# A change to a kernel

A Trainium2 kernel in Tile for eight cores. Each change is traced through the code before it is run; then its result is given, and at the end why.

## The inputs

From the reference program:

~~~python
kernel_name = 'mk_adaln_d1_jaxref_r8_d33931'
~~~

The reference program's inputs, by name, type and shape, before any split over the cores:

~~~text
L0_attn_x: bfloat16 [2, 1024, 256]
L0_attn_weight_qkv: bfloat16 [3072, 256]
L0_attn_weight_proj: bfloat16 [256, 2048]
L0_ffn_SU_ug: bfloat16 [256]
L0_ffn_SU_dp: bfloat16 [1024]
L0_ffn_Wscale_ug: bfloat16 [2048]
L0_ffn_Wscale_dp: bfloat16 [256]
L0_ffn_W_up: bfloat16 [1024, 256]
L0_ffn_W_gate: bfloat16 [1024, 256]
L0_ffn_W_down: bfloat16 [256, 1024]
L0_c: bfloat16 [2, 256]
L0_wmod: bfloat16 [256, 1536]
~~~

## The kernel

This version passes the check below.

~~~python
import contextlib
import numpy as np
import ml_dtypes
import concourse.bass as bass
from concourse import mybir
BF = mybir.dt.bfloat16
F32 = mybir.dt.float32
ALU = mybir.AluOpType
ACTF = mybir.ActivationFunctionType
G8 = [list(range(8))]
XB = 1
SCALE = 1.0 / float(np.sqrt(128.0))
def input_shard_spec():
    all8 = ("core_a", "core_b", "hbm")
    grp = ("core_b", "hbm")
    return {
        "L0_attn_x": ("core_a", None, None),
        "L0_c": ("core_a", None),
        "L0_attn_weight_qkv": (grp, None),
        "L0_attn_weight_proj": (None, grp),
        "L0_ffn_W_up": (all8, None),
        "L0_ffn_W_gate": (all8, None),
        "L0_ffn_W_down": (all8, None),
    }
def _hadamard(n):
    h = np.ones((1, 1), np.float32)
    while h.shape[0] < n:
        h = np.block([[h, h], [h, -h]])
    return h
def _consts():
    had = _hadamard(128)
    k = np.arange(128)
    mask = np.where(k[None, :] >= k[:, None], 3.0e38, 0.0).astype(np.float32)
    sel = np.zeros((128, 4, 128), np.float32)
    for r in range(8):
        for p in range(16):
            for blk in range(4):
                sel[r * 16 + p, blk, (blk * 16 + p) * 2 + r // 4] = 1.0
    return np.concatenate([mask, had, -had, sel.reshape(128, 512)], axis=1).astype(ml_dtypes.bfloat16)
def kernel(tc, ins, outs):
    nc = tc.nc
    out = outs[0]
    iddram = nc.inline_tensor(np.eye(128, dtype=np.float32).astype(ml_dtypes.bfloat16), name="kident")
    cdram = nc.inline_tensor(_consts(), name="kconsts")
    with contextlib.ExitStack() as es:
        cp = es.enter_context(tc.tile_pool(name="const", bufs=1))
        wk = es.enter_context(tc.tile_pool(name="work", bufs=2))
        wo = es.enter_context(tc.tile_pool(name="wo", bufs=3))
        ep = es.enter_context(tc.tile_pool(name="ep", bufs=1))
        pp = es.enter_context(tc.tile_pool(name="pp", bufs=6))
        psS = es.enter_context(tc.psum_pool(name="psS", bufs=2))
        psO = es.enter_context(tc.psum_pool(name="psO", bufs=4))
        psM = es.enter_context(tc.psum_pool(name="psM", bufs=2))
        ms = contextlib.ExitStack()
        ms.enter_context(tc.manual_schedule())
        def mps(name="m", dt=F32, w=512):
            return psM.tile([128, w], dt, name=name, tag="m")
        def sps(name="s", dt=F32, w=512):
            return psS.tile([128, w], dt, name=name, tag="s")
        def ops(name="o", dt=F32, w=258):
            return psO.tile([128, w], dt, name=name, tag="o")
        xt = cp.tile([128, 8, 256], BF, name="xt")
        xr = ins["L0_attn_x"][0].rearrange("(t p) f -> p t f", p=128)
        cc2 = cp.tile([128, 2], BF, name="cc2")
        ident = cp.tile([128, 128], BF, name="ident")
        wm = cp.tile([128, 2, 1536], BF, name="wm")
        wmr = ins["L0_wmod"].rearrange("(t p) f -> p t f", p=128)
        wq = cp.tile([128, 6, 256], BF, name="wq")
        kc = cp.tile([128, 896], BF, name="kc")
        mask = kc[:, 0:128]
        had = kc[:, 128:256]
        nhad = kc[:, 256:384]
        sel = kc[:, 384:896].rearrange("p (b t) -> p b t", b=4)
        rows = cp.tile([14, 128], BF, name="rows")
        wug = cp.tile([128, 2, 256], BF, name="wug")
        wdn = cp.tile([32, 1024], BF, name="wdn")
        wp = cp.tile([128, 2, 512], BF, name="wp")
        nc.sync.dma_start(out=xt[:, 0:2, :], in_=xr[:, 0:2, :])
        nc.sync.dma_start(out=cc2[:], in_=ins["L0_c"][0].rearrange("(t p) -> p t", p=128))
        nc.sync.dma_start(out=xt[:, 2:4, :], in_=xr[:, 2:4, :])
        nc.sync.dma_start(out=ident[:], in_=iddram[:, :])
        nc.sync.dma_start(out=wq[:], in_=ins["L0_attn_weight_qkv"].rearrange("(t p) f -> p t f", p=128))
        nc.sync.dma_start(out=wm[:, :, 0:512], in_=wmr[:, :, 0:512])
        nc.sync.dma_start(out=xt[:, 4:8, :], in_=xr[:, 4:8, :])
        nc.sync.dma_start(out=kc[:], in_=cdram[:, :])
        nc.sync.dma_start(out=wm[:, :, 512:1536], in_=wmr[:, :, 512:1536])
        nc.sync.dma_start(out=rows[0:8, :], in_=ins["L0_ffn_SU_dp"].rearrange("(t f) -> t f", f=128))
        nc.sync.dma_start(out=rows[8:10, :], in_=ins["L0_ffn_SU_ug"].rearrange("(t f) -> t f", f=128))
        nc.sync.dma_start(out=rows[10:12, :], in_=ins["L0_ffn_Wscale_dp"].rearrange("(t f) -> t f", f=128))
        pid = nc.sync.partition_id()
        ws = ins["L0_ffn_Wscale_ug"].rearrange("(u t f) -> u t f", u=2, f=128)
        nc.sync.dma_start(out=rows[12:14, :], in_=ws[:, bass.ds(pid, 1), :].rearrange("u t f -> (u t) f"))
        nc.sync.dma_start(out=wp[:], in_=ins["L0_attn_weight_proj"].rearrange("(t p) f -> p t f", p=128))
        nc.sync.dma_start(out=wug[:, 0, :], in_=ins["L0_ffn_W_up"][:, :])
        nc.sync.dma_start(out=wug[:, 1, :], in_=ins["L0_ffn_W_gate"][:, :])
        nc.sync.dma_start(out=wdn[:], in_=ins["L0_ffn_W_down"][:, :])
        wrm = cp.tile([128, 512], BF, name="wrm")
        nc.vector.memset(wrm[:], 0.0)
        tl = cp.tile([128, 1], F32, name="tl")
        nc.scalar.activation(tl[:], wrm[:, 0:1], ACTF.Tanh)
        vS = cp.tile([128, 8, 130], BF, name="vS")
        nc.vector.memset(vS[:, :, 128:130], 1.0)
        wps = mps("warm")
        def warm(n, w=512):
            for _ in range(n):
                nc.tensor.matmul(wps[:, 0:w], lhsT=wrm[:, 0:128], rhs=wrm[:, 0:w], start=True, stop=True)
        warm(9)
        stats = cp.tile([128, 8, 6], F32, name="stats")
        mv = cp.tile([128, 8, 2], F32, name="mv")
        rstd = cp.tile([128, 8], F32, name="rstd")
        ve = cp.tile([128, 8], F32, name="ve")
        nhalf = cp.tile([128, 8], F32, name="nhalf")
        nc.gpsimd.memset(nhalf[:], -0.5)
        nmr = cp.tile([128, 8], F32, name="nmr")
        xn = cp.tile([128, 8, 256], BF, name="xn")
        hT = cp.tile([128, 2, 1024], BF, name="hT")
        qT = cp.tile([128, 8, 4, 128], BF, name="qT")
        kT = cp.tile([128, 1024], BF, name="kT")
        wqT = cp.tile([128, 2, 768], BF, name="wqT")
        modT = cp.tile([128, 12], F32, name="modT")
        g1a = cp.tile([128, 2], F32, name="g1a")
        def ln_stats(j, n=2):
            for t in range(2 * j, 2 * j + n):
                nc.vector.bn_stats(stats[:, t, :], xt[:, t, :])
            for t in range(2 * j, 2 * j + n):
                nc.vector.bn_aggr(mv[:, t, :], stats[:, t, :])
            s = slice(2 * j, 2 * j + n)
            nc.vector.tensor_scalar(ve[:, s], mv[:, s, 1], 1e-5, None, ALU.add)
            nc.gpsimd.tensor_tensor(rstd[:, s], ve[:, s], nhalf[:, s], ALU.pow)
        def norm_dve(t):
            nc.vector.tensor_scalar(xn[:, t, :], xt[:, t, :], mv[:, t, 0:1], rstd[:, t:t + 1], ALU.subtract, ALU.mult)
        def norm_act(t):
            nc.vector.scalar_tensor_tensor(nmr[:, t:t + 1], mv[:, t, 0:1], -1.0, rstd[:, t:t + 1], ALU.mult, ALU.mult)
            nc.scalar.activation(xn[:, t, :], xt[:, t, :], ACTF.Identity, scale=rstd[:, t:t + 1], bias=nmr[:, t:t + 1])
        def ln_transpose(j):
            p0 = ops("xT", BF, 256)
            p1 = ops("xT", BF, 256)
            for u in range(2):
                for f, ps in ((0, p0), (1, p1)):
                    nc.tensor.transpose(ps[:, u * 128:u * 128 + 128], xn[:, 2 * j + u, f * 128:f * 128 + 128], ident[:])
            nc.scalar.activation(hT[:, 0, j * 256:j * 256 + 256], p0[:], ACTF.Identity, scale=g1a[:, 0:1], bias=modT[:, 0:1])
            nc.vector.tensor_scalar(hT[:, 1, j * 256:j * 256 + 256], p1[:], g1a[:, 1:2], modT[:, 1:2], ALU.mult, ALU.add)
        def k_half(hf):
            tok = slice(hf * 512, hf * 512 + 512)
            ps = ops("k", F32, 512)
            for t in range(2):
                nc.tensor.matmul(ps[:], lhsT=wqT[:, t, 512:640], rhs=hT[:, t, tok], start=(t == 0), stop=(t == 1))
            nc.scalar.copy(kT[:, tok], ps[:])
        def q_half(hf, h):
            tok = slice(hf * 512, hf * 512 + 512)
            ps = ops("q", F32, 512)
            for t in range(2):
                nc.tensor.matmul(ps[:], lhsT=wqT[:, t, h * 128:h * 128 + 128], rhs=hT[:, t, tok], start=(t == 0), stop=(t == 1))
            dst = qT[:, 4 * hf:4 * hf + 4, h, :]
            src = ps[:].rearrange("p (b q) -> p b q", b=4)
            if hf == 0 or h != 3:
                nc.scalar.copy(dst, src)
            else:
                nc.vector.tensor_copy(dst, src)
        def v_half(hf):
            ps = ops("v", F32, 512)
            for m in range(4):
                for t in range(2):
                    nc.tensor.matmul(ps[:, m * 128:m * 128 + 128], lhsT=hT[:, t, hf * 512 + m * 128:hf * 512 + m * 128 + 128], rhs=wqT[:, t, 640:768], start=(t == 0), stop=(t == 1))
            nc.vector.tensor_copy(vS[:, 4 * hf:4 * hf + 4, 0:128], ps[:].rearrange("p (m d) -> p m d", m=4))
        ln_stats(0)
        ch = cp.tile([128, 2], F32, name="ch")
        nc.vector.tensor_scalar(ch[:], cc2[:], 0.5, None, ALU.mult)
        th = cp.tile([128, 2], F32, name="th")
        nc.scalar.activation(th[:], cc2[:], ACTF.Tanh, scale=0.5)
        scT = cp.tile([128, 2], BF, name="scT")
        nc.vector.scalar_tensor_tensor(scT[:], th[:], 1.0, ch[:], ALU.add, ALU.mult)
        ps = mps("mod1")
        ln_stats(1)
        pws = []
        for t in range(2):
            pw = sps("wt", BF, 768)
            for m in range(6):
                nc.tensor.transpose(pw[:, m * 128:m * 128 + 128], wq[:, m, t * 128:t * 128 + 128], ident[:])
            pws.append(pw)
        norm_act(1)
        norm_dve(0)
        nc.scalar.copy(wqT[:, 0, :], pws[0][:])
        for o in range(4):
            for t in range(2):
                nc.tensor.matmul(ps[:, o:o + 1], lhsT=wm[:, t, o * 128:o * 128 + 128], rhs=scT[:, t:t + 1], start=(t == 0), stop=(t == 1))
        norm_dve(2)
        norm_dve(3)
        nc.vector.tensor_scalar(g1a[:], ps[:, 2:4], 1.0, None, ALU.add)
        nc.vector.tensor_copy(modT[:, 0:4], ps[:, 0:4])
        nc.vector.tensor_copy(wqT[:, 1, :], pws[1][:])
        ln_transpose(0)
        warm(1)
        ln_transpose(1)
        warm(1)
        ln_stats(2)
        ln_stats(3)
        for t in range(4, 8):
            norm_dve(t)
        k_half(0)
        q_half(0, 0)
        q_half(0, 1)
        q_half(0, 2)
        q_half(0, 3)
        v_half(0)
        vec = cp.tile([128, 14], F32, name="vec")
        def t_vec():
            ps = mps("vt", BF, 16)
            nc.tensor.transpose(ps[:, 0:14], rows[:], ident[0:14, 0:14])
            nc.vector.tensor_copy(vec[:], ps[:, 0:14])
        def clamp_gate(dst, src, tmp):
            nc.gpsimd.tensor_scalar(tmp, src, 0.0, 2.0, ALU.is_ge, ALU.mult)
            nc.gpsimd.tensor_scalar(tmp, tmp, -1.0, None, ALU.add)
            nc.gpsimd.tensor_tensor(dst, src, tmp, ALU.mult)
            nc.gpsimd.tensor_scalar(dst, dst, 0.25, None, ALU.max)
            nc.gpsimd.tensor_tensor(dst, dst, tmp, ALU.mult)
        def diag(dst, col):
            nc.gpsimd.tensor_tensor(dst, ident[:], col.broadcast_to([128, 128]), ALU.mult)
        gate = cp.tile([128, 12], F32, name="gate")
        gtmp = cp.tile([128, 12], F32, name="gtmp")
        dga = cp.tile([128, 2, 128], BF, name="dga")
        pay = cp.tile([128, 784], BF, name="pay")
        nc.vector.memset(pay[:, 780:784], 0.0)
        def t_mod():
            ps = mps("mod2")
            for o in range(4, 12):
                for t in range(2):
                    nc.tensor.matmul(ps[:, o:o + 1], lhsT=wm[:, t, o * 128:o * 128 + 128], rhs=scT[:, t:t + 1], start=(t == 0), stop=(t == 1))
            nc.vector.tensor_copy(modT[:, 4:12], ps[:, 4:12])
            clamp_gate(gate[:, 4:12], modT[:, 4:12], gtmp[:, 4:12])
            for t in range(2):
                diag(dga[:, t, :], gate[:, 4 + t:5 + t])
        def t_payx():
            gw = wk.tile([128, 6], F32, name="gw")
            nc.gpsimd.tensor_scalar(gw[:, 0:2], modT[:, 8:10], 1.0, None, ALU.add)
            nc.gpsimd.tensor_copy(gw[:, 2:4], modT[:, 6:8])
            nc.gpsimd.tensor_tensor(gw[:, 4:6], gate[:, 10:12], vec[:, 10:12], ALU.mult)
            nc.gpsimd.tensor_copy(pay[:, 768:774], gw[:])
            nc.gpsimd.tensor_tensor(pay[:, 774:780], gw[:], pay[:, 768:774], ALU.subtract)
        wpT = cp.tile([128, 4, 256], BF, name="wpT")
        def t_wp(pr):
            ps = mps("wpt")
            for h in range(2):
                for t in range(2):
                    nc.tensor.matmul(ps[:, h * 256 + t * 128:h * 256 + t * 128 + 128], lhsT=wp[:, t, (2 * pr + h) * 128:(2 * pr + h) * 128 + 128], rhs=dga[:, t, :], start=True, stop=True)
            nc.scalar.copy(wpT[:, 2 * pr:2 * pr + 2, :], ps[:].rearrange("p (h f) -> p h f", h=2))
        dg = cp.tile([128, 2, 128], BF, name="dg")
        wt1 = cp.tile([128, 2, 256], BF, name="wt1")
        wd1 = cp.tile([128, 256], BF, name="wd1")
        bt = [cp.tile([128, 8, 32], F32, name="bt%d" % s) for s in range(4)]
        wall = cp.tile([128, 8, 784], BF, name="wall")
        def t_dg():
            for u in range(2):
                diag(dg[:, u, :], vec[:, 12 + u:13 + u])
        def t_wt1():
            ps = mps("wt1p")
            for t in range(2):
                for u in range(2):
                    nc.tensor.matmul(ps[:, t * 256 + u * 128:t * 256 + u * 128 + 128], lhsT=wug[:, u, t * 128:t * 128 + 128], rhs=dg[:, u, :], start=True, stop=True)
            nc.scalar.copy(wt1[:], ps[:].rearrange("p (t f) -> p t f", t=2))
        def t_wdt():
            ps = mps("wdt", BF, 256)
            for b in range(8):
                nc.tensor.transpose(ps[:, b * 32:b * 32 + 32], wdn[:, b * 128:b * 128 + 128], ident[0:32, 0:32])
            nc.vector.tensor_copy(wd1[:], ps[:])
        def t_wh():
            ps = mps("wh")
            for a in range(2):
                for t in range(2):
                    nc.tensor.matmul(ps[:, a * 256:a * 256 + 256], lhsT=(nhad if a == 1 and t == 1 else had), rhs=wt1[:, t, :], start=(t == 0), stop=(t == 1))
            for a in range(2):
                nc.vector.tensor_scalar(pay[:, a * 256:a * 256 + 256], ps[:, a * 256:a * 256 + 256], vec[:, 8 + a:9 + a], 1.0 / 16.0, ALU.mult, ALU.mult)
        def t_wdh():
            ps = mps("wdh", F32, 256)
            nc.tensor.matmul(ps[:], lhsT=had, rhs=wd1[:], start=True, stop=True)
            nc.vector.tensor_scalar(bt[0][:].rearrange("p b o -> p (b o)"), ps[:], 1.0 / 32.0, None, ALU.mult)
            for s in range(3):
                src = bt[s][:].rearrange("p (a c d) o -> p c a (d o)", c=2, d=1 << s)
                dst = bt[s + 1][:].rearrange("p (a c d) o -> p c a (d o)", c=2, d=1 << s)
                nc.gpsimd.tensor_tensor(dst[:, 0], src[:, 0], src[:, 1], ALU.add)
                nc.gpsimd.tensor_tensor(dst[:, 1], src[:, 0], src[:, 1], ALU.subtract)
            nc.gpsimd.tensor_tensor(pay[:, 512:768].rearrange("p (b o) -> p b o", b=8), bt[3][:], vec[:, 0:8].unsqueeze(2).broadcast_to([128, 8, 32]), ALU.mult)
        def exch(dst, src, **pat):
            with tc.collective(replica_groups=G8, shared_outs=[dst], sems=1) as cc:
                (recv,) = cc.sems
                inc = cc.remote_dma_broadcast_einops(dst, src, remote_sem=recv, **pat)
                cc.wait_inc(recv, inc, acquire=[dst])
        def send_part(cc, sem, c):
            return cc.remote_dma_broadcast_einops(rec[c][:], part[c][:].rearrange("p b f -> p (b f)"), remote_sem=sem, rearrange="R (p S) f -> S (R p) f")
        def exch_part(c):
            with tc.collective(replica_groups=G8, shared_outs=[rec[c][:]], sems=1) as cc:
                (recv,) = cc.sems
                inc = send_part(cc, recv, c)
                cc.wait_inc(recv, inc, acquire=[rec[c][:]])
        def t_wgather():
            exch(wall[:], pay[:], repeat="R p f -> S p R f")
        GB = cp.tile([128, 256], F32, name="GB")
        gcol = cp.tile([128, 4, 64, 2], BF, name="gcol")
        mx = cp.tile([128, 2, 4], F32, name="mx")
        def t_gcol():
            nc.vector.tensor_tensor(mx[:], wall[:, 0:8:4, 768:772], wall[:, 0:8:4, 774:778], ALU.add)
            for b in range(2):
                for hl in range(2):
                    nc.gpsimd.tensor_copy(gcol[:, 2 * hl:2 * hl + 2, :, b], wall[:, 4 * b, 772 + 6 * hl:774 + 6 * hl].unsqueeze(2).broadcast_to([128, 2, 64]))
        def t_GB():
            ps = ops("gb", F32, 256)
            for t in range(2):
                for hl in range(2):
                    nc.tensor.matmul(ps[:, t * 128:t * 128 + 128], lhsT=gcol[:, 2 * hl + t].rearrange("p q b -> p (q b)"), rhs=ident[:], start=(hl == 0), stop=(hl == 1))
            nc.scalar.copy(GB[:], ps[:])
        rl = cp.tile([128, 8, 4], F32, name="rl")
        SPLIT = [(0, 4), (4, XB), (4 + XB, 3 - XB), (7, 1)]
        part = [cp.tile([128, w, 256], BF, name="part%d" % c) for c, (_, w) in enumerate(SPLIT)]
        rec = [cp.tile([128, w * 256], BF, name="rec%d" % c) for c, (_, w) in enumerate(SPLIT)]
        home = {b0 + j: (c, j) for c, (b0, w) in enumerate(SPLIT) for j in range(w)}
        def pdst(i):
            c, j = home[i]
            return part[c][:, j, :]
        def rsrc(i):
            c, j = home[i]
            return rec[c][:, j * 256:j * 256 + 256]
        order = [3, 0, 1, 4, 2, 5, 6, 7]
        units = []
        for i in order:
            ks = list(range(i))
            ks.insert((i + 1) // 2, i)
            for n, k in enumerate(ks):
                units.append((i, k, n == 0, n == len(ks) - 1))
        P = {}
        O = {}
        def emit_qk(u):
            i, k, first, last = units[u]
            s = sps()
            nc.tensor.matmul(s[:], lhsT=kT[:, k * 128:k * 128 + 128], rhs=qT[:, i].rearrange("p h q -> p (h q)"), start=True, stop=True)
            p = pp.tile([128, 4, 128], BF, name="p", tag="p")
            if u == len(units) - 1:
                for j in range(2):
                    nc.scalar.activation(p[:, 2 * j:2 * j + 2].rearrange("p h q -> p (h q)"), s[:, j * 256:j * 256 + 256], ACTF.Exp, scale=SCALE)
            else:
                nc.scalar.activation(p[:].rearrange("p h q -> p (h q)"), s[:], ACTF.Exp, scale=SCALE)
            if k == i:
                nc.vector.tensor_tensor(p[:], p[:], mask.unsqueeze(1).broadcast_to([128, 4, 128]), ALU.min)
            P[u] = p
        def emit_pv(u):
            i, k, first, last = units[u]
            if first:
                O[i] = [ops(), ops()]
            p = P.pop(u)
            for h in range(4):
                o = O[i][h // 2]
                nc.tensor.matmul(o[:, (h % 2) * 129:(h % 2) * 129 + 129], lhsT=p[:, h, :], rhs=vS[:, k, 0:129], start=(first and h % 2 == 0), stop=(last and h % 2 == 1), skip_group_check=True)
            if last:
                on = wo.tile([128, 4, 128], BF, name="on", tag="on")
                def rec_l(j):
                    ov = O[i][j][:].rearrange("p (h d) -> p h d", h=2)
                    nc.vector.reciprocal(rl[:, i, 2 * j:2 * j + 2], ov[:, :, 128])
                late = u == len(units) - 1
                rec_l(0)
                if not late:
                    rec_l(1)
                for j in range(2):
                    if late and j == 1:
                        rec_l(1)
                    ov = O[i][j][:].rearrange("p (h d) -> p h d", h=2)
                    nc.vector.tensor_tensor(on[:, 2 * j:2 * j + 2, :], ov[:, :, 0:128], rl[:, i, 2 * j:2 * j + 2].unsqueeze(2).broadcast_to([128, 2, 128]), ALU.mult)
                return on
        def emit_tr(i, on):
            pt = mps("oT", BF)
            for h in range(4):
                nc.tensor.transpose(pt[:, h * 128:h * 128 + 128], on[:, h, :], ident[:])
            ot = wk.tile([128, 4, 128], BF, name="ot", tag="ot")
            nc.vector.tensor_copy(ot[:].rearrange("p h q -> p (h q)"), pt[:])
            return ot
        def proj_mm(i, ot):
            pj = mps("pj", F32, 256)
            for h in range(4):
                nc.tensor.matmul(pj[:], lhsT=ot[:, h, :], rhs=wpT[:, h, :], start=(h == 0), stop=(h == 3))
            return pj
        def proj_out(i, pj):
            nc.vector.scalar_tensor_tensor(pdst(i), xt[:, i, :], 0.25, pj[:], ALU.mult, ALU.add)
        def emit_proj(i, ot):
            proj_out(i, proj_mm(i, ot))
        def finish_last(i, on, between):
            ots = []
            for j in range(2):
                pt = (mps if j == 0 else ops)("oT", BF, 256)
                for h in range(2):
                    nc.tensor.transpose(pt[:, h * 128:h * 128 + 128], on[:, 2 * j + h, :], ident[:])
                ot = wk.tile([128, 2, 128], BF, name="otl", tag="otl")
                nc.vector.tensor_copy(ot[:].rearrange("p h q -> p (h q)"), pt[:])
                ots.append(ot)
                if j == 0:
                    between()
            pj = ops("pj", F32, 256)
            for h in range(4):
                nc.tensor.matmul(pj[:], lhsT=ots[h // 2][:, h % 2, :], rhs=wpT[:, h, :], start=(h == 0), stop=(h == 3))
            nc.vector.scalar_tensor_tensor(pdst(i), xt[:, i, :], 0.25, pj[:], ALU.mult, ALU.add)
        okc = cp.tile([128, 2, 32], F32, name="okc")
        okb = cp.tile([128, 1], BF, name="okb")
        onec = cp.tile([128, 128], BF, name="onec")
        nc.gpsimd.memset(onec[:], 1.0)
        badf = cp.tile([128, 1], BF, name="badf")
        def check_sums():
            rlv = rl[:].rearrange("p b h -> p (b h)")
            nc.gpsimd.tensor_scalar(okc[:, 0], rlv, 1e-20, None, ALU.is_ge)
            nc.gpsimd.tensor_scalar(okc[:, 1], rlv, 1e20, None, ALU.is_le)
            nc.gpsimd.tensor_tensor(okc[:, 0], okc[:, 0], okc[:, 1], ALU.mult)
            for w in (16, 8, 4, 2):
                nc.gpsimd.tensor_tensor(okc[:, 0, 0:w], okc[:, 0, 0:w], okc[:, 0, w:2 * w], ALU.add)
            nc.gpsimd.tensor_tensor(okb[:], okc[:, 0, 0:1], okc[:, 0, 1:2], ALU.add)
        def count_bad():
            pc = ops("cnt", F32, 2)
            nc.tensor.matmul(pc[:, 0:1], lhsT=onec[:], rhs=okb[:], start=True, stop=True)
            nc.vector.tensor_scalar(badf[:], pc[:, 0:1], 4095.5, None, ALU.is_lt)
        def put_flag(yo):
            nc.gpsimd.tensor_copy(yo[:, 256:258], badf[:].broadcast_to([128, 2]))
        class Tok:
            def __init__(self, tag, blocks):
                self.tag, self.blocks = tag, blocks
                self.m = 32 * len(blocks)
            def t(self, name, shape, dt):
                return wk.tile(shape, dt, name=name + self.tag, tag=name + self.tag)
            def sel(self, px):
                self.sel_mm(px)
                self.stats()
                self.rstd()
            def sel_mm(self, px):
                m = self.m
                for j, blk in enumerate(self.blocks):
                    nc.tensor.matmul(px, lhsT=sel[:, j, 0:m], rhs=rsrc(blk), start=(j == 0), stop=(j == len(self.blocks) - 1))
                self.px = px
            def stats(self):
                self.st = self.t("st", [self.m, 6], F32)
                nc.vector.bn_stats(self.st[:], self.px)
            def rstd(self):
                m = self.m
                m2 = self.t("m2", [m, 4], F32)
                nc.vector.bn_aggr(m2[:, 0:2], self.st[:])
                nc.vector.tensor_scalar(m2[:, 3:4], m2[:, 1:2], 1e-5, None, ALU.add)
                nc.gpsimd.tensor_tensor(m2[:, 2:3], m2[:, 3:4], nhalf[0:m, 0:1], ALU.pow)
                self.m2 = m2
            def norm(self):
                self.xc = self.t("xc", [self.m, 256], BF)
                nc.vector.tensor_scalar(self.xc[:], self.px, self.m2[:, 0:1], None, ALU.subtract)
            def scale_diag(self):
                self.rd = self.t("rd", [self.m, self.m], BF)
                nc.vector.tensor_scalar(self.rd[:], ident[0:self.m, 0:self.m], self.m2[:, 2:3], None, ALU.mult)
            def copy_x1(self):
                self.x1 = self.t("x1", [self.m, 256], F32)
                nc.scalar.copy(self.x1[:], self.px)
            def tr_mm(self, pts):
                for t in range(2):
                    nc.tensor.matmul(pts[t], lhsT=self.xc[:, t * 128:t * 128 + 128], rhs=self.rd[:], start=True, stop=True)
            def down(self, lhs, n):
                if n == 0:
                    self.py = ops("py", F32, 256)
                    self.yo = self.t("yo", [self.m, 258], BF)
                for k in (2 * n, 2 * n + 1):
                    nc.tensor.matmul(self.py[0:self.m, :].rearrange("p (r o) -> p r o", r=8), lhsT=lhs(k), rhs=wall[:, :, 512 + k * 32:544 + k * 32], start=(k == 0), stop=(k == 7))
            def fin(self, between=None):
                y1 = self.t("y1", [self.m, 256], F32)
                nc.vector.tensor_tensor(y1[:], self.py[0:self.m, :], GB[0:self.m, :], ALU.mult)
                if between is not None:
                    between()
                nc.vector.tensor_tensor(self.yo[:, 0:256], y1[:], self.x1[:], ALU.add)
            def gather(self, flag=False, split=1):
                yo, n = self.yo, self.m // split
                w = 258 if flag else 256
                ev = ep.tile([128, 8, w], BF, name="ev" + self.tag, tag="ev" + self.tag)
                H = [slice(q, q + n) for q in range(0, self.m, n)]
                with tc.collective(replica_groups=G8, shared_outs=[ev[:]], sems=split) as cc:
                    incs = [cc.remote_dma_broadcast_einops(ev[h, :, :], yo[h, 0:w], remote_sem=sem, repeat="R p f -> S p R f") for h, sem in zip(H, cc.sems)]
                    for h, sem, inc in zip(H, cc.sems, incs):
                        cc.wait_inc(sem, inc, acquire=[ev[h, :, :]])
                for h in H:
                    t0 = self.blocks[0] * 128 + h.start * 4
                    if flag:
                        for b in range(2):
                            dst = out[b, t0:t0 + n * 4, :].rearrange("(q r) f -> q r f", r=8)
                            nc.sync.dma_start(out=dst, in_=ev[h.start + b:h.stop:2, :, 0:256])
                    else:
                        dst = out[:, t0:t0 + n * 4, :].rearrange("b (q r) f -> q b (r f)", r=8)
                        nc.sync.dma_start(out=dst, in_=ev[h, :, :].rearrange("p r f -> p (r f)"))
                return ev
        class Ffn:
            def __init__(self, tag, N):
                self.tag, self.N = tag, N
                self.h2 = wk.tile([128, 2, N], BF, name="h2" + tag, tag="h2" + tag)
                self.gT = wk.tile([128, 8, N], BF, name="gT" + tag, tag="gT" + tag)
            def tr_out(self, pts, spread):
                for t in range(2):
                    for b in range(2):
                        wx = mx[:, b, :]
                        src = pts[t].rearrange("p (q b) -> p b q", b=2)[:, b, :]
                        dst = self.h2[:, t, :].rearrange("p (q b) -> p b q", b=2)[:, b, :]
                        if t == 0 or not spread:
                            nc.scalar.activation(dst, src, ACTF.Identity, scale=wx[:, t:t + 1], bias=wx[:, 2 + t:3 + t])
                        else:
                            nc.vector.tensor_scalar(dst, src, wx[:, t:t + 1], wx[:, 2 + t:3 + t], ALU.mult, ALU.add)
            def _ug(self, dst, n, off):
                N = self.N
                for r in range(2):
                    for t in range(2):
                        nc.tensor.matmul(dst[:, r * N:r * N + N], lhsT=wall[:, 2 * n + r, t * 256 + off:t * 256 + off + 128], rhs=self.h2[:, t, :], start=(t == 0), stop=(t == 1))
            def gate(self, n):
                pg = sps("pg", F32, 2 * self.N)
                self._ug(pg, n, 128)
                self.sg = wo.tile([128, 2 * self.N], F32, name="sg" + self.tag, tag="sg" + self.tag)
                nc.scalar.activation(self.sg[:], pg[:], ACTF.Silu)
            def up(self, n):
                pu = ops("pu", F32, 2 * self.N)
                self._ug(pu, n, 0)
                nc.vector.tensor_tensor(self.gT[:, 2 * n:2 * n + 2, :].rearrange("p r q -> p (r q)"), self.sg[:], pu[:], ALU.mult)
            def cols(self, c0, n):
                return lambda k: self.gT[:, k, c0:c0 + n]
        NX = 32 * XB
        NA, NB = 128 + NX, 128 - NX
        def toks():
            return Tok("A", [0, 1, 2, 3]), Tok("X", list(range(4, 4 + XB))), Tok("B", list(range(4 + XB, 8)))
        TA, TX, TB = toks()
        fa, fb = Ffn("a", NA), Ffn("b", NB)
        sh = {}
        def pair_views():
            pt = ops("x2T", F32, 2 * NA)
            return [pt[:, t * NA:t * NA + NA] for t in range(2)]
        def one_views():
            return [p("x2T", F32, NB)[:] for p in (mps, ops)]
        def selA(T, X):
            sh["px"] = ops("x1", F32, 512)
            T.sel(sh["px"][:, 0:256])
        def selX(X):
            X.sel(sh["px"][0:X.m, 256:512])
        def pair_tr(T, X):
            sh["pt"] = pair_views()
            T.tr_mm([p[:, 0:128] for p in sh["pt"]])
            X.tr_mm([p[:, 128:NA] for p in sh["pt"]])
        nu = len(units)
        todo = {u: [] for u in range(nu + 12)}
        def at(u, f):
            todo[u].append(f)
        at(0, lambda: k_half(1))
        at(0, lambda: q_half(1, 0))
        at(1, t_vec)
        at(1, t_mod)
        at(1, t_dg)
        at(1, lambda: q_half(1, 1))
        at(2, lambda: q_half(1, 2))
        at(3, lambda: q_half(1, 3))
        at(3, lambda: v_half(1))
        at(8, t_wdt)
        at(5, lambda: t_wp(0))
        at(6, lambda: t_wp(1))
        at(10, t_wdh)
        at(11, t_wt1)
        at(11, t_payx)
        at(13, t_wh)
        at(15, t_wgather)
        at(28, lambda: selA(TA, TX))
        at(29, t_gcol)
        at(29, TA.norm)
        at(30, lambda: selX(TX))
        at(31, TA.scale_diag)
        at(31, TX.norm)
        at(32, t_GB)
        at(32, TX.scale_diag)
        at(34, lambda: pair_tr(TA, TX))
        emit_qk(0)
        ln_transpose(2)
        ln_transpose(3)
        emit_qk(1)
        for u in range(nu):
            if u + 2 < nu:
                emit_qk(u + 2)
            on = emit_pv(u)
            if on is not None:
                i = units[u][0]
                cell = {}
                def f_tr(i=i, on=on, cell=cell):
                    cell["ot"] = emit_tr(i, on)
                def f_pj(i=i, cell=cell):
                    emit_proj(i, cell["ot"])
                if u < nu - 1:
                    at(u + 3, f_tr)
                    if i != 6:
                        at(u + 6, f_pj)
                    else:
                        cell6 = cell
                    if i == 2:
                        at(u + 6, lambda: exch_part(0))
                    if i == (2 if XB == 1 else 5):
                        at(u + 6, lambda: exch_part(1))
                else:
                    last = (lambda f: finish_last(i, on, f),)
            for f in todo[u]:
                f()
        for u in range(nu, nu + 12):
            for f in todo[u]:
                f()
        fa.tr_out(sh["pt"], spread=False)
        nc.scalar.activation(tl[:], wrm[:, 0:1], ACTF.Silu)
        pj6 = proj_mm(6, cell6["ot"])
        last[0](lambda: proj_out(6, pj6))
        with tc.collective(replica_groups=G8, shared_outs=[rec[2][:], rec[3][:]], sems=2) as cc:
            incs = [send_part(cc, cc.sems[j], 2 + j) for j in range(2)]
            check_sums()
            for j in range(2):
                cc.wait_inc(cc.sems[j], incs[j], acquire=[rec[2 + j][:]])
        for n in range(2):
            fa.gate(n)
            fa.up(n)
        TA.copy_x1()
        fa.gate(2)
        pxb = ops("x1", F32, 256)
        TB.sel_mm(pxb[0:NB, :])
        TB.stats()
        fa.up(2)
        TB.rstd()
        fa.gate(3)
        fa.up(3)
        TX.copy_x1()
        count_bad()
        for n in range(4):
            TA.down(fa.cols(0, 128), n)
        TB.norm()
        put_flag(TA.yo)
        TA.fin(between=TB.scale_diag)
        kt = mps("keep", F32, 256)
        def keep(n):
            for _ in range(n):
                nc.tensor.matmul(kt[:], lhsT=wrm[:, 0:128], rhs=wrm[:, 0:256], start=True, stop=True)
        for n in range(3):
            TX.down(fa.cols(128, NX), n)
        ptb = one_views()
        TB.tr_mm(ptb)
        fb.tr_out(ptb, spread=True)
        TX.down(fa.cols(128, NX), 3)
        TB.copy_x1()
        TX.fin()
        keep(3)
        ev = TA.gather(flag=True)
        flag = cp.tile([1, 8], mybir.dt.int32, name="flag")
        fsum = cp.tile([1, 8], F32, name="fsum")
        TX.gather()
        nc.gpsimd.tensor_copy(fsum[:], ev[0:1, :, 256])
        for w in (4, 2, 1):
            nc.gpsimd.tensor_tensor(fsum[:, 0:w], fsum[:, 0:w], fsum[:, w:2 * w], ALU.add)
        nc.gpsimd.tensor_copy(flag[:], fsum[:])
        for n in range(4):
            fb.gate(n)
            fb.up(n)
        for n in range(4):
            TB.down(fb.cols(0, NB), n)
        TB.fin()
        TB.gather(split=4)
        ms.close()
        sl = es.enter_context(tc.tile_pool(name="slow", bufs=2))
        rv = nc.values_load(flag[0:1, 0:1], min_val=0, max_val=8)
        with tc.If(rv > 0, preferred_fallthrough_block=False):
            mk = sl.tile([128, 128], F32, name="mk", tag="mk")
            pm = mps("mk", BF, 128)
            nc.tensor.transpose(pm[:], mask, ident[:])
            nc.vector.tensor_scalar(mk[:], pm[:], 1.5e38, 2.0, ALU.subtract, ALU.mult)
            for i in range(8):
                n = i + 1
                on = wo.tile([128, 4, 128], BF, name="on", tag="on")
                for h in range(4):
                    sc = sl.tile([128, 1024], F32, name="sc", tag="sc")
                    for k0 in range(0, n, 4):
                        w = min(4, n - k0) * 128
                        ps = sps("ss")
                        nc.tensor.matmul(ps[:, 0:w], lhsT=qT[:, i, h, :], rhs=kT[:, k0 * 128:k0 * 128 + w], start=True, stop=True)
                        nc.scalar.copy(sc[:, k0 * 128:k0 * 128 + w], ps[:, 0:w])
                    nc.vector.tensor_tensor(sc[:, i * 128:n * 128], sc[:, i * 128:n * 128], mk[:], ALU.min)
                    rm = sl.tile([128, 2], F32, name="rm", tag="rm")
                    nc.vector.reduce_max(rm[:, 0:1], sc[:, 0:n * 128], axis=mybir.AxisListType.X)
                    nc.vector.tensor_scalar(rm[:, 1:2], rm[:, 0:1], -SCALE, None, ALU.mult)
                    pe = sl.tile([128, 1024], BF, name="pe", tag="pe")
                    nc.scalar.activation(pe[:, 0:n * 128], sc[:, 0:n * 128], ACTF.Exp, scale=SCALE, bias=rm[:, 1:2])
                    pt = sps("pt", BF, 1024)
                    for k in range(n):
                        nc.tensor.transpose(pt[:, k * 128:k * 128 + 128], pe[:, k * 128:k * 128 + 128], ident[:])
                    pq = sl.tile([128, 1024], BF, name="pq", tag="pq")
                    nc.vector.tensor_copy(pq[:, 0:n * 128], pt[:, 0:n * 128])
                    o = ops("os", F32, 129)
                    for k in range(n):
                        nc.tensor.matmul(o[:], lhsT=pq[:, k * 128:k * 128 + 128], rhs=vS[:, k, 0:129], start=(k == 0), stop=(k == n - 1))
                    rs = sl.tile([128, 1], F32, name="rs", tag="rs")
                    nc.vector.reciprocal(rs[:], o[:, 128:129])
                    nc.vector.tensor_scalar(on[:, h, :], o[:, 0:128], rs[:], None, ALU.mult)
                emit_proj(i, emit_tr(i, on))
            for c in range(4):
                exch_part(c)
            SA, SX, SB = toks()
            selA(SA, SX)
            selX(SX)
            for T in (SA, SX):
                T.norm()
                T.scale_diag()
                T.copy_x1()
            pair_tr(SA, SX)
            pxs = ops("x1", F32, 256)
            SB.sel(pxs[0:NB, :])
            SB.norm()
            SB.scale_diag()
            SB.copy_x1()
            pts = one_views()
            SB.tr_mm(pts)
            ga, gb = Ffn("a", NA), Ffn("b", NB)
            ga.tr_out(sh["pt"], spread=False)
            gb.tr_out(pts, spread=False)
            for f in (ga, gb):
                for n in range(4):
                    f.gate(n)
                    f.up(n)
            for T, lhs in ((SA, ga.cols(0, 128)), (SX, ga.cols(128, NX)), (SB, gb.cols(0, NB))):
                for n in range(4):
                    T.down(lhs, n)
                T.fin()
                T.gather()
~~~

## The check

Each version is built for the chip and then run in the instruction-level simulator with its race detector on. The run must end, and the outputs must be finite and agree with the reference within bounds. A version can fail by a data race, a semaphore race, a deadlock, NaN or inf, wrong values, a read of memory that it has not written, or a refusal by the build. The simulator fills memory that was never written with NaN and refuses most reads of bytes that still belong to an earlier tile. Tile gives a tile its slot at its first write; tiles of one tag take their slots in the order in which the code first writes them, while other ready work may be reordered; a deadlock over slots is found when the kernel is built.

## Change 1, to the kernel above

~~~diff
--- before.py
+++ after.py
@@ -303,7 +303,7 @@
                 for hl in range(2):
                     nc.gpsimd.tensor_copy(gcol[:, 2 * hl:2 * hl + 2, :, b], wall[:, 4 * b, 772 + 6 * hl:774 + 6 * hl].unsqueeze(2).broadcast_to([128, 2, 64]))
         def t_GB():
-            ps = ops("gb", F32, 256)
+            ps = mps("gb", F32, 256)
             for t in range(2):
                 for hl in range(2):
                     nc.tensor.matmul(ps[:, t * 128:t * 128 + 128], lhsT=gcol[:, 2 * hl + t].rearrange("p q b -> p (q b)"), rhs=ident[:], start=(hl == 0), stop=(hl == 1))
@@ -412,8 +412,6 @@
             pc = ops("cnt", F32, 2)
             nc.tensor.matmul(pc[:, 0:1], lhsT=onec[:], rhs=okb[:], start=True, stop=True)
             nc.vector.tensor_scalar(badf[:], pc[:, 0:1], 4095.5, None, ALU.is_lt)
-        def put_flag(yo):
-            nc.gpsimd.tensor_copy(yo[:, 256:258], badf[:].broadcast_to([128, 2]))
         class Tok:
             def __init__(self, tag, blocks):
                 self.tag, self.blocks = tag, blocks
@@ -463,25 +461,31 @@
                 if between is not None:
                     between()
                 nc.vector.tensor_tensor(self.yo[:, 0:256], y1[:], self.x1[:], ALU.add)
-            def gather(self, flag=False, split=1):
-                yo, n = self.yo, self.m // split
-                w = 258 if flag else 256
-                ev = ep.tile([128, 8, w], BF, name="ev" + self.tag, tag="ev" + self.tag)
-                H = [slice(q, q + n) for q in range(0, self.m, n)]
-                with tc.collective(replica_groups=G8, shared_outs=[ev[:]], sems=split) as cc:
-                    incs = [cc.remote_dma_broadcast_einops(ev[h, :, :], yo[h, 0:w], remote_sem=sem, repeat="R p f -> S p R f") for h, sem in zip(H, cc.sems)]
-                    for h, sem, inc in zip(H, cc.sems, incs):
-                        cc.wait_inc(sem, inc, acquire=[ev[h, :, :]])
-                for h in H:
-                    t0 = self.blocks[0] * 128 + h.start * 4
-                    if flag:
+            def recv_tile(self, w=256):
+                self.w = w
+                self.ev = ep.tile([self.m, 8, w], BF, name="ev" + self.tag, tag="ev" + self.tag)
+                return self.ev[:]
+            def send(self, cc, sems):
+                n = self.m // len(sems)
+                self.got = []
+                for j, sem in enumerate(sems):
+                    h = slice(j * n, j * n + n)
+                    inc = cc.remote_dma_broadcast_einops(self.ev[h, :, :], self.yo[h, 0:self.w], remote_sem=sem, repeat="R p f -> S p R f")
+                    self.got.append((h, sem, inc))
+            def take(self, cc):
+                for h, sem, inc in self.got:
+                    cc.wait_inc(sem, inc, acquire=[self.ev[h, :, :]])
+            def store(self, engs):
+                for j, (h, _, _) in enumerate(self.got):
+                    eng = engs[j % len(engs)]
+                    t0, n = self.blocks[0] * 128 + h.start * 4, h.stop - h.start
+                    if self.w != 256:
                         for b in range(2):
                             dst = out[b, t0:t0 + n * 4, :].rearrange("(q r) f -> q r f", r=8)
-                            nc.sync.dma_start(out=dst, in_=ev[h.start + b:h.stop:2, :, 0:256])
+                            eng.dma_start(out=dst, in_=self.ev[h.start + b:h.stop:2, :, 0:256])
                     else:
                         dst = out[:, t0:t0 + n * 4, :].rearrange("b (q r) f -> q b (r f)", r=8)
-                        nc.sync.dma_start(out=dst, in_=ev[h, :, :].rearrange("p r f -> p (r f)"))
-                return ev
+                        eng.dma_start(out=dst, in_=self.ev[h, :, :].rearrange("p r f -> p (r f)"))
         class Ffn:
             def __init__(self, tag, N):
                 self.tag, self.N = tag, N
@@ -521,15 +525,14 @@
         fa, fb = Ffn("a", NA), Ffn("b", NB)
         sh = {}
         def pair_views():
-            pt = ops("x2T", F32, 2 * NA)
+            pt = sps("x2T", F32, 2 * NA)
             return [pt[:, t * NA:t * NA + NA] for t in range(2)]
         def one_views():
             return [p("x2T", F32, NB)[:] for p in (mps, ops)]
         def selA(T, X):
-            sh["px"] = ops("x1", F32, 512)
-            T.sel(sh["px"][:, 0:256])
+            T.sel(ops("x1", F32, 256)[:])
         def selX(X):
-            X.sel(sh["px"][0:X.m, 256:512])
+            X.sel(ops("x1", F32, 256)[0:X.m, :])
         def pair_tr(T, X):
             sh["pt"] = pair_views()
             T.tr_mm([p[:, 0:128] for p in sh["pt"]])
@@ -555,15 +558,15 @@
         at(11, t_payx)
         at(13, t_wh)
         at(15, t_wgather)
-        at(28, lambda: selA(TA, TX))
-        at(29, t_gcol)
-        at(29, TA.norm)
+        at(28, t_gcol)
+        at(29, lambda: selA(TA, TX))
         at(30, lambda: selX(TX))
+        at(30, TA.norm)
         at(31, TA.scale_diag)
         at(31, TX.norm)
         at(32, t_GB)
-        at(32, TX.scale_diag)
-        at(34, lambda: pair_tr(TA, TX))
+        at(33, TX.scale_diag)
+        at(35, lambda: pair_tr(TA, TX))
         emit_qk(0)
         ln_transpose(2)
         ln_transpose(3)
@@ -609,49 +612,53 @@
             fa.gate(n)
             fa.up(n)
         TA.copy_x1()
+        TX.copy_x1()
         fa.gate(2)
         pxb = ops("x1", F32, 256)
         TB.sel_mm(pxb[0:NB, :])
         TB.stats()
+        TB.rstd()
         fa.up(2)
-        TB.rstd()
         fa.gate(3)
         fa.up(3)
-        TX.copy_x1()
         count_bad()
         for n in range(4):
             TA.down(fa.cols(0, 128), n)
         TB.norm()
-        put_flag(TA.yo)
-        TA.fin(between=TB.scale_diag)
+        TB.scale_diag()
         kt = mps("keep", F32, 256)
         def keep(n):
             for _ in range(n):
                 nc.tensor.matmul(kt[:], lhsT=wrm[:, 0:128], rhs=wrm[:, 0:256], start=True, stop=True)
-        for n in range(3):
-            TX.down(fa.cols(128, NX), n)
         ptb = one_views()
         TB.tr_mm(ptb)
-        fb.tr_out(ptb, spread=True)
-        TX.down(fa.cols(128, NX), 3)
-        TB.copy_x1()
-        TX.fin()
-        keep(3)
-        ev = TA.gather(flag=True)
+        for n in range(4):
+            TX.down(fa.cols(128, NX), n)
+        nc.gpsimd.tensor_copy(TX.yo[:, 256:258], badf[0:NX, :].broadcast_to([NX, 2]))
         flag = cp.tile([1, 8], mybir.dt.int32, name="flag")
-        fsum = cp.tile([1, 8], F32, name="fsum")
-        TX.gather()
-        nc.gpsimd.tensor_copy(fsum[:], ev[0:1, :, 256])
-        for w in (4, 2, 1):
-            nc.gpsimd.tensor_tensor(fsum[:, 0:w], fsum[:, 0:w], fsum[:, w:2 * w], ALU.add)
-        nc.gpsimd.tensor_copy(flag[:], fsum[:])
-        for n in range(4):
-            fb.gate(n)
-            fb.up(n)
-        for n in range(4):
-            TB.down(fb.cols(0, NB), n)
-        TB.fin()
-        TB.gather(split=4)
+        fsum = cp.tile([1, 2], F32, name="fsum")
+        fjunk = cp.tile([1, 8], F32, name="fjunk")
+        nc.gpsimd.memset(fsum[:], 0.0)
+        with tc.collective(replica_groups=G8, shared_outs=[TA.recv_tile(), TX.recv_tile(258), TB.recv_tile()], sems=7) as cc:
+            TA.fin(between=lambda: fb.tr_out(ptb, spread=True))
+            TA.send(cc, cc.sems[0:2])
+            TB.copy_x1()
+            TX.fin()
+            TX.send(cc, cc.sems[2:3])
+            for n in range(4):
+                fb.gate(n)
+                fb.up(n)
+            for n in range(4):
+                TB.down(fb.cols(0, NB), n)
+            TB.fin()
+            TB.send(cc, cc.sems[3:7])
+            for T in (TA, TX, TB):
+                T.take(cc)
+        nc.scalar.activation(fjunk[:], TX.ev[0:1, :, 256], ACTF.Copy, accum_out=fsum[:, 0:1])
+        nc.scalar.copy(flag[:], fsum[:, 0:1].broadcast_to([1, 8]))
+        TA.store([nc.sync])
+        TX.store([nc.sync])
+        TB.store([nc.sync, nc.scalar])
         ms.close()
         sl = es.enter_context(tc.tile_pool(name="slow", bufs=2))
         rv = nc.values_load(flag[0:1, 0:1], min_val=0, max_val=8)
@@ -715,5 +722,8 @@
             for T, lhs in ((SA, ga.cols(0, 128)), (SX, ga.cols(128, NX)), (SB, gb.cols(0, NB))):
                 for n in range(4):
                     T.down(lhs, n)
-                T.fin()
-                T.gather()
+                with tc.collective(replica_groups=G8, shared_outs=[T.recv_tile()], sems=1) as cc:
+                    T.fin()
+                    T.send(cc, cc.sems)
+                    T.take(cc)
+                T.store([nc.sync])
~~~

### Trace

1. Hunks in order.
   - `t_GB`: PSUM tile from `psO` tag "o" to `psM` tag "m".
   - `put_flag` removed.
   - `Tok.gather` split into `recv_tile`, `send`, `take`, `store`; `ev` is now `[self.m, 8, w]`, bufs=1.
   - `pair_views`: tag "o" to tag "s". `selA`/`selX`: two tag "o" tiles instead of one shared 512-wide tile.
   - Schedule: `t_gcol` 29→28, `selA` 28→29, `TA.norm` 29→30, `TX.scale_diag` 32→33, `pair_tr` 34→35.
   - Tail: `TX.copy_x1`, `TB.rstd` and `TB.scale_diag` earlier; no `keep` calls; flag in `TX.yo`; one collective with `sems=7` around compute; flag sum on ScalarE; stores on sync and scalar.
   - Slow path: one collective per token group with `fin` inside.

2. Units per block in `order` are 4,1,2,5,3,6,7,8, ending at 4,5,7,12,15,21,28,36, so `nu`=36 and block 7 is units 28–35. Does tag "o" (4 slots) still suffice? At u=28 `O[7]` takes two. At u=29 `selA` takes one and at u=30 `selX` one: four. `O[6]` finished at u=27 and its reads are VectorE work ahead of these. No other "o" tile is first written until `finish_last`, because "gb" and "x2T" have left the tag. There "oT" and "pj" take the two slots that the normalisation of `O[7]` frees.

3. Next come `fa.up(0)` and `fa.up(1)`, before `TA.copy_x1()`. The two x1 tiles are still held. Would a fixed rotation put pu0 on the slot of TA's x1? ScalarE's copy sits behind `gate(1)`'s Silu, whose matmuls sit behind `up(0)` on TensorE, so rotation would be a cycle. The old code decides the allocation rule: O7a, O7b, x1, gb, x2T were five "o" tiles, with x2T written at u=34 before unit 35's PV matmuls, so rotation onto O7a would have hung there. Slots come from a free pool. pu0 takes oT's or pj's slot, both freed by VectorE work that precedes it. No cycle.

4. Tail of "o": pxb, pu2, pu3 and cnt are first written after both x1 copies are issued. `TA.down` takes a freed pu slot, ptb[1] another, `TX.py` another. Held at the peak: pxb (until `TB.copy_x1`), TA.py, ptb[1], TX.py, which is four. `TB.norm`, needed by `TB.tr_mm`, runs on VectorE, reads only pxb among the tag "o" tiles and precedes `TB.tr_mm` in program order. `fb.up(0)` needs a fifth; before it in program order are `TA.fin`'s read of py, `fb.tr_out`, `TB.copy_x1` and `TX.fin`, none of which waits for an `fb` matmul. Closed.

5. Tag "s" (2 slots). `pair_tr` runs in `todo[35]`, after `emit_pv(35)`; s34 and s35 are released by their Exps, and PV 35 already needs Exp 35. x2T is 2·160·4 = 1280 bytes, inside one 2 KiB bank. It lives until `fa.tr_out`, all on ScalarE ahead of the first Silu. `gate(0)` uses the other slot and `gate(1)` reuses x2T's. No wait points forward.

6. Tag "m" (2 slots). At u=30 `f_tr` for block 6 writes oT6; at u=32 gb, released by `nc.scalar.copy(GB[:], ps[:])`. Block 5's pj was at u=26. Then pj6 and the first `finish_last` oT hold two slots; pj6 is read in `between()`, after oT's copy to `ot`, and the second transpose uses "o". `kt` is now never written; since slots come at first write, it takes none, and ptb[0] can have its slot.

7. Data order after the moves. `t_gcol` at 28 reads `wall`, filled by the exchange at 15. `selA` at 29 reads rec[0], acquired by `exch_part(0)` at u=14+6=20; `selX` reads rec[1], also sent at 20. `TA.norm` at 30 follows `rstd` in `sel` at 29. `TX.scale_diag` at 33 precedes `pair_tr` at 35, and `mx` precedes `tr_out`. Each read has an earlier writer.

8. Accumulation flags: in `t_GB` the t=0 group closes before t=1 begins. The Trainium skill's PSUM page says `first_mm` clears bits and not data, so the finished half survives. `tr_mm`'s pieces in the shared x2T bank are single matmuls. Closed.

9. Send geometry. TA: m=128, two sems, n=64, slices 0:64 and 64:128, `t0` 0 and 256, 256 rows each, q=32, b=2, r·f=2048: 64×2048 elements on both sides. TB: m=96, four sems, n=24, `t0` 640+0, 96, 192, 288, each 96 rows; the last ends at 1024. TX: w=258, n=32, `t0`=512, per b 16 partitions (step 2) into q=16, r=8. Rows 0–511, 512–639, 640–1023 are covered once.

10. Bytes sent: `TX.yo[:, 256:258]` is written by GpSimd from `badf[0:NX, :]`, and columns 0:256 by `TX.fin` before `TX.send`. `TX.yo` exists since `TX.down(…, 0)`. TA sends 0:256 only, so its unwritten columns 256:258 are not read. No NaN source.

11. Collective: could the waits meet foreign increments? Slices are sems 0–1 (TA), 2 (TX), 3–6 (TB): seven distinct, one DMA each, matching the skill's DMA page on not sharing a semaphore between transfers in flight. `take` runs after all sends are issued, so a queue that blocks on the first wait holds back none of this core's sends. Compute inside depends on nothing received here. Every core runs the same order, so no cross-core cycle. How the builder places the ready signals is not printed; the earlier collective already traced compute (`check_sums`) between send and wait.

12. Flag: `nc.scalar.activation(fjunk[:], TX.ev[0:1, :, 256], ACTF.Copy, accum_out=fsum[:, 0:1])`. The input is [1,8] with stride 258 after `take` acquired it. `fsum` is fp32 and zeroed first, so adding or overwriting gives the same sum. The skill's activation-table page gives the accumulator as an fp32 sum along the free dim. `badf` is equal on all partitions (ones matmul), so partition 0 carries each core's flag. `flag` gets the sum converted to int32, an integer 0–8 within `values_load`'s range. Tile orders the same-engine read of `fsum`.

13. Stores: sync and scalar both issue HWDGE and target disjoint rows. The slow path rewrites `out` after the If, as a separate scheduled unit, with `evA/X/B` re-allocated at bufs=1 after their stores; `SX.recv_tile()` at 256 fits the slot. `sh["px"]` has no remaining reader. SBUF: the eight-byte-wide changes are trivial (evX +32 bytes, evA −32, `fjunk` small).

14. Weighing: no step leaves a fault. The riskiest new accesses are the two x1 tiles filling tag "o" next to `O[7]`, closed by `sps("x2T"…)` and `mps("gb"…)` leaving that tag; and the wide collective, closed by `for T in (TA, TX, TB): T.take(cc)` after every send. Remaining doubt is the builder's treatment of a seven-semaphore collective and the accumulator form. The forecast is a pass.

Verdict before the run: it passes the check (chance of passing: 80 in 100).

### Result

The version passed the check.

## Why change 1 passed

A near version was refused by the build:

~~~text
AssertionError: tensor_copy partition size mismatch: AP[0] has 32 partitions, AP[1] has 128 partitions
~~~

From that version to this one:

~~~diff
--- before.py
+++ after.py
@@ -413,6 +413,4 @@
             nc.tensor.matmul(pc[:, 0:1], lhsT=onec[:], rhs=okb[:], start=True, stop=True)
             nc.vector.tensor_scalar(badf[:], pc[:, 0:1], 4095.5, None, ALU.is_lt)
-        def put_flag(yo):
-            nc.gpsimd.tensor_copy(yo[:, 256:258], badf[:].broadcast_to([128, 2]))
         class Tok:
             def __init__(self, tag, blocks):
@@ -637,5 +635,5 @@
         for n in range(4):
             TX.down(fa.cols(128, NX), n)
-        put_flag(TX.yo)
+        nc.gpsimd.tensor_copy(TX.yo[:, 256:258], badf[0:NX, :].broadcast_to([NX, 2]))
         flag = cp.tile([1, 8], mybir.dt.int32, name="flag")
         fsum = cp.tile([1, 2], F32, name="fsum")
~~~

The place most easily broken is the flag's move from `TA.yo` to `TX.yo`. `TA.yo` has 128 partitions; `TX.yo` is made in `down` as `self.t("yo", [self.m, 258], BF)` with `m` = 32·1 = 32. The near version still called `put_flag(TX.yo)`, whose source is `badf[:].broadcast_to([128, 2])`. The message names that pair: `AP[0] has 32 partitions, AP[1] has 128 partitions`. The rule is the builder's, from the message: both operands of a `tensor_copy` must span equally many partitions. This version writes `badf[0:NX, :].broadcast_to([NX, 2])` with `NX = 32 * XB` = 32, so both sides have 32. In the passing kernel `put_flag(TA.yo)` met 128 with 128.

The narrower source loses nothing: `onec` is all ones over 128 columns, so each partition of `badf` holds the same count's verdict.

In the wide collective each send has its own semaphore (2 + 1 + 4 = 7). By a settled rule `cc.wait_inc` executes nothing by default; later uses of the buffers in `acquire=` wait. Both the flag's read of `TX.ev` and the stores come after `T.take(cc)`, so they are covered.

The trace in hindsight. Steps 10 and 12 touch the deciding line: step 10 quotes `badf[0:NX, :]` and step 12 gives the reason that partition 0 suffices, but neither compares 32 with 32 partitions. Step 11 is false in "a queue that blocks on the first wait": by default `cc.wait_inc` executes nothing and holds no engine. Step 13 is wrong in two details that do not change its conclusion: the `ev` width changes are 32 bytes per partition, as its own figures say, not "eight-byte-wide", and the slow path stores to `out` inside the `If`, not after it. Step 3 infers free-pool slots from the old code, and step 11 leaves ready signals unprinted. The pass settles its doubts about the seven-semaphore collective and `accum_out` for the check; a chip run is not run.

To carry over. When a helper sized for one tile is pointed at a smaller one, compare the partition counts of both operands of each copy: here `yo` shrank from 128 to 32 partitions and the source had to shrink with it.
